# Differential causal attention with gated feed-forward block and residual add

A Trainium2 kernel in raw Bass, and a series of changes to it. Each change is traced through the code, then its result is given.

The kernel runs five engine programs over one 1024-token block, ordered only by counted semaphores. PE projects queries, keys and values, forms score tiles in PSUM, and accumulates probabilities times `v_all` into `ps` bank 6, one half of 512 queries of one head group at a time. ACT evaluates activations, Pool zeroes causal strips of `probs` and prepares constants, and DVE transposes each finished half out of bank 6 with `take`, normalises it and forms the difference of the two branches. A gated FFN with FP8 operands runs partly before and partly beside attention, with its results passing through bank 7 and `ffn`. A norm bound sets `flag`, which selects an extra pass, `maxima`, when a fixed softmax shift would not be safe.

## The inputs

The reference program's inputs, by name, type and shape:

~~~text
L0_attn_x: float32 [1, 1024, 256]
L0_attn_Wqkv: float32 [256, 768]
L0_attn_Wproj: float32 [256, 256]
L0_attn_lambda_q1: float32 [8]
L0_attn_lambda_k1: float32 [8]
L0_attn_lambda_q2: float32 [8]
L0_attn_lambda_k2: float32 [8]
L0_ffn_w_gating: float32 [2, 256, 1024]
L0_ffn_w_linear: float32 [1024, 256]
~~~

## The kernel

This version passes the check below. Parts that the changes do not touch are left out, as marked.

~~~python
import math
from contextlib import ExitStack
import concourse.bass as bass
from concourse import mybir
ALU = mybir.AluOpType
ACT = mybir.ActivationFunctionType
AX_X = mybir.AxisListType.X
F32 = mybir.dt.float32
BF16 = mybir.dt.bfloat16
FP8 = mybir.dt.float8e4
I32 = mybir.dt.int32
F32R = mybir.dt.float32r
P = 128
T = 1024
C = 256
TB = T // P
KC = C // P
HEADS = 16
DK = 8
DV = 16
HG = 4
J = 4
BR = 2
GROUPS = HG * BR
HID = 1024
HC = HID // P
HALF = 512
NPART = 3
VW = DV + 1
RING = 4
EPS = 1e-5
LAMBDA_INIT = 0.8 - 0.6 * math.exp(-0.3)
SCALE = 1.0 / math.sqrt(DK)
NEG = -3.0e38
MARGIN = 1.02
SAFE = 40.0
MINOR = P // 2
def diagonal(at, a, c):
    b, d = a + 1, c + 1
    return [(at, b, FULL, b * P, MINOR), (at + 64, d, FULL, d * P, MINOR),
            (at + 128, b, EARLY, b * P + MINOR, MINOR), (at + 128, a, EARLY, a * P, MINOR),
            (at + 192, d, EARLY, d * P + MINOR, MINOR), (at + 192, c, EARLY, c * P, MINOR),
            (at + 256, a, FULL, a * P + MINOR, MINOR), (at + 320, c, FULL, c * P + MINOR, MINOR)]
FULL, EARLY = 0, 1
CHUNKS = [
# ... lines 46 to 63 left out
MASKED = (0, 7, 9, 11)
OPENS = ((0, 0), (2, 1), (8, 1), (10, 1))
CLOSES = ((2, 0), (8, 0), (10, 0), (16, 0))
NC = len(CHUNKS)
PAIRS = GROUPS // 2
ALL = PAIRS * NC
ITEMS = ALL * J
STARTS = list(range(0, ITEMS // 2, 3)) + [ITEMS // 2] + list(range(ITEMS // 2 + 2, ITEMS, 3)) + [ITEMS]
UNITS = len(STARTS) - 1
BRANCH = UNITS // 2
KEPT = 6
STACKS = 4
QK_UNITS = [(0, 0), (1, 0), (0, 1), (1, 1), (2, 0), (3, 0), (2, 1), (3, 1)]
FFN = [(h, c) for h in range(2) for c in range(HC)]
PAIR = [2, 3, 0, 1, 2, 3, 0, 1, 2, 0, 1, 3, 0, 1, 2, 3]
QK_BANK = (4, 5, 0, 1)
NORM_BANK = (7, 4, 2, 3)
WARM_UP = 18
Y_BANK = (7, 7, 5, 5, 0, 1, 2, 3)
V_AT = {0: (2,), 1: (3,), 2: (4,), 3: (5,), 4: (6,), 5: (7,)}
QK_AT = {8: (4, 0, 0, 512), 13: (4, 1, 0, 512), 21: (5, 0, 0, 512), 25: (5, 1, 0, 512), 29: (6, 0, 0, 512),
         32: (6, 1, 0, 512), 37: (7, 0, 0, 512), 39: (7, 1, 0, 512)}
NORM_AT = {17: 0, 28: 1, 35: 2, 42: 3}
DOWN_AT = {47: (0, 0, 8), 50: (1, 0, 8), 54: (2, 0, 8), 58: (3, 0, 8), 62: (4, 0, 8), 66: (5, 0, 8), 70: (6, 0, 8),
           74: (7, 0, 8)}
LATER = {20: 6, 26: 6, **{k: 4 for k in range(57, 63)}, 63: 3, 64: 3, 65: 3, 66: 2, 67: 2}
def unit_of(item):
    return max(n for n in range(UNITS) if STARTS[n] <= item)
def last_unit(k):
    return unit_of(k * J + J - 1)
def due(k):
    return last_unit(k) + LATER.get(k, 5)
def ends(g):
    return last_unit(g // 2 * NC + (8, 16)[g % 2])
def begins(g):
    return unit_of((g // 2 * NC + (0, 8)[g % 2]) * J)
def masks_until(k):
    return 2 * (k // NC * len(MASKED) + MASKED.index(k % NC) + 1)
class Own:
    def __init__(self, eng, sem):
        self.eng, self.sem, self.n = eng, sem, 0
    def mark(self, ins):
        ins.then_inc(self.sem, 1)
        self.n += 1
    def wait(self):
        self.eng.wait_ge(self.sem, self.n)
    def step(self, ins):
        self.mark(ins)
        self.wait()
def diff_attention_ffn_kernel(nc, x, w_qkv, w_proj, lq1, lk1, lq2, lk2, w_gating, w_linear, out):
    x_rows = x[0].rearrange("(i m p) c -> p i m c", m=4, p=MINOR)
    out_rows = out[0].rearrange("(i m p) c -> p i m c", m=4, p=MINOR)
    halves = ((0, slice(0, 4, 3)), (MINOR, slice(1, 3)))
    with ExitStack() as ctx:
        def sb(name, shape, dt):
            return ctx.enter_context(nc.sbuf_tensor(name, shape, dt))
        def sem(name):
            return ctx.enter_context(nc.semaphore(name))
        ps = ctx.enter_context(nc.psum_tensor("ps", [P, 8, HALF], F32))
# ... lines 123 to 125 left out
        def early(words):
            at = taken[0]
            taken[0] += words
            assert taken[0] <= KEPT * J * HALF
            return arena[:, at:at + words]
        w_gate = early(2 * KC * HID).rearrange("p (g k h) -> p g k h", g=2, k=KC)
        w_lin = early(HC * C).rearrange("p (c n) -> p c n", c=HC)
        xn = early(TB * C).rearrange("p (b c) -> p b c", b=TB)
        early(T)
        early(T)
        early(T)
        gated = early(T).bitcast(BF16).rearrange("p (r n) -> p r n", r=RING)
        y = arena[:, 4 * T:6 * T].rearrange("p (b c) -> p b c", b=TB)
        full = arena[:, 0:2 * T].rearrange("p (i t) -> p i t", i=2)
        k_one = arena[:, 2 * T:3 * T]
        max_rest = arena[0:HG * J, 3 * T:5 * T].rearrange("p (a t) -> p a t", a=2)
        max_now = arena[:, 6 * T:6 * T + TB * J].rearrange("p (b j) -> p b j", b=TB)
        max_all = arena[:, 7 * T:7 * T + TB * HG * J].rearrange("p (b j) -> p b j", b=TB)
        max_junk = arena[:, 5 * T:6 * T].bitcast(BF16).rearrange("p (a t) -> p a t", a=2)
        area8 = sb("area8", [P, 16 * T], FP8)
# ... lines 146 to 156 left out
        fin = xn_t[:, :, :].rearrange("p k t -> p (k t)").rearrange("p (b g d) -> p b g d", b=32, g=HG)
        x_sb = sb("x_sb", [P, TB, C], F32)
        w_p = sb("w_p", [P, 2, C], F32)
        ffn = sb("ffn", [P, TB // 2, HALF], BF16)
        parts = sb("parts", [P, 4, 2, T], F32R)
        parts_f32 = parts[:, :, :, :].bitcast(F32)
# ... lines 163 to 165 left out
        k_st = sb("k_st", [P, STACKS, T], F32R)
        v_all = sb("v_all", [P, 2, HG, TB, J * VW], F32)
        ident = sb("ident", [P, P], F32)
        picks = sb("picks", [P, BR, P], BF16)
        stats = sb("stats", [P, TB, 6], F32)
        mean_var = sb("mean_var", [P, TB, 2], F32)
        rstd = sb("rstd", [P, 3, TB], F32)
        lam_in = sb("lam_in", [P, 4, DK], F32)
        lam_w = sb("lam_w", [P, 16], F32)
# ... lines 175 to 186 left out
        m_dram = nc.dram_tensor("m_parts", [BR, HG * J, NPART, T], BF16, kind="Internal").ap()
        x_in = [sem(f"x_in{b}") for b in range(TB // 2)]
        wq_in, wg_in, wl_in, wp_in, lam_in_s = (sem(n) for n in (
            "wq_in", "wg_in", "wl_in", "wp_in", "lam_in_s"))
        ident_set, causal_set, v_ones, ones_set, picks_set = (sem(n) for n in (
            "ident_set", "causal_set", "v_ones", "ones_set", "picks_set"))
        dve_own, pool_own, dve_general0, dve_went_on = (sem(n) for n in (
            "dve_own", "pool_own", "dve_general0", "dve_went_on"))
        dve_general = [dve_general0, sem("dve_general1")]
        var_ready, root_ready, xn_ready, xt_ready, xt_out, x8_ready = (sem(n) for n in (
            "var_ready", "root_ready", "xn_ready", "xt_ready", "xt_out", "x8_ready"))
        qk_ready, hi_ready, low_ready, v_ready, v_out, early_out, zeros_set = (sem(n) for n in (
            "qk_ready", "hi_ready", "low_ready", "v_ready", "v_out", "early_out", "zeros_set"))
        w8_ready, wl8_ready, up_ready, gelu_ready, hidden_ready, down_ready, ffn_out, res_ready = (sem(n) for n in (
            "w8_ready", "wl8_ready", "up_ready", "gelu_ready", "hidden_ready", "down_ready", "ffn_out", "res_ready"))
        dots_ready, lam_exp = sem("dots_ready"), sem("lam_exp")
        squared, norms_ready, norms_taken = (sem(n) for n in ("squared", "norms_ready", "norms_taken"))
        round_ready, round_taken = sem("round_ready"), sem("round_taken")
        flag_ready, shift_ready = sem("flag_ready"), sem("shift_ready")
# ... lines 206 to 209 left out
        m_in = [[sem(f"m_in{br}_{s}") for s in range(2)] for br in range(BR)]
        scores_ready, exp_done, masked = sem("scores_ready"), sem("exp_done"), sem("masked")
        o_ready, o_taken = sem("o_ready"), sem("o_taken")
        ms_ready, rms_ready, out_t_ready, y_ready, y_added, y_copied, y_out = (sem(n) for n in (
# ... lines 214 to 216 left out
        def _(sp):
            for i in (0, 2):
                for p0, rows in halves:
                    sp.dma_start(x_sb[p0:p0 + MINOR, 2 * i:2 * i + 2, :], x_rows[:, i, rows, :]).then_inc(x_in[i], 16)
            for k in range(KC):
                sp.dma_start(w_q[:, k, :], w_qkv[k * P:(k + 1) * P, :]).then_inc(wq_in, 16)
# ... lines 223 to 233 left out
            def stack(g):
                br, hg = g // HG, g % HG
                for c in range(4):
                    sp.dma_start(q_st[c:P:4, g % STACKS, :].bitcast(F32),
                                 parts_f32[32 * hg:32 * hg + 32, 2 * br, c % 2, :]).then_inc(st_in[g], 16)
                    sp.dma_start(k_st[c:P:4, g % STACKS, :].bitcast(F32),
                                 parts_f32[32 * hg:32 * hg + 32, 2 * br + 1, c // 2, :]).then_inc(st_in[g], 16)
            def maxima(g):
                br, hg = g // HG, g % HG
                for j in range(J):
                    sp.dma_start(m_now[32 * j:32 * j + NPART, g % 2, :], m_dram[br, hg * J + j]
                                 ).then_inc(m_in[br][g % 2], 16)
            def second(i):
                sp.wait_ge(scores_ready, ends(i) + 1)
                sp.wait_ge(low_ready, 8)
                stack(HG + i)
# ... lines 250 to 269 left out
            with sp.If(large2 == 1):
                sp.wait_ge(max_split[1], 1)
                sp.dma_start(m_dram[1], max_parts).then_inc(m_written[1], 16)
                sp.wait_ge(m_written[1], 16)
                for g in range(HG, GROUPS):
                    if g >= HG + 2:
                        sp.wait_ge(scores_ready, ends(g - 2) + 1)
                    maxima(g)
            for n, b in enumerate((0, 2, 4)):
                sp.wait_ge(y_added, n + 1)
                if b == 4:
                    sp.wait_ge(y_copied, 1)
                for p0, rows in halves:
                    sp.dma_start(out_rows[:, b // 2, rows, :], y[p0:p0 + MINOR, b:b + 2, :]).then_inc(y_out, 16)
            sp.wait_ge(y_added, 4)
            for p0, rows in ((0, 3), (MINOR, 2)):
                sp.dma_start(out_rows[:, 3, rows, :], y[p0:p0 + MINOR, 7, :]).then_inc(y_out, 16)
            sp.wait_ge(y_out, 16 * 10)
        @block.gpsimd
        def _(pool):
            own = Own(pool, pool_own)
            own.step(pool.memset(ident[:, :], 0.0))
            pool.affine_select(out=ident[:, :], in_=ident[:, :], pattern=[[-1, P]], compare_op=ALU.not_equal,
                               fill=1.0, base=0, channel_multiplier=1).then_inc(ident_set, 1)
            pool.memset(v_all[:, FULL, :, :, :].rearrange("p g b (j w) -> p (g b j) w", j=J)[:, :, DV:DV + 1], 1.0
                        ).then_inc(v_ones, 1)
            own.step(pool.memset(v_all[:, EARLY, :, :, :], 0.0))
            pool.sem_inc(zeros_set, 1)
            own.step(pool.memset(picks[:, :, :], 0.0))
            for br in range(BR):
                v = picks[:, br, :].rearrange("p (c g s j) -> p c g s j", c=4, g=HG, s=BR)[:, :, :, br, :]
                own.step(pool.memset(v, 1.0))
                own.step(pool.affine_select(out=v, in_=v, pattern=[[0, 4], [-J * DK, HG], [-DK, J]],
                                            compare_op=ALU.is_ge, fill=0.0, base=0, channel_multiplier=1))
                pool.affine_select(out=v, in_=v, pattern=[[0, 4], [J * DK, HG], [DK, J]], compare_op=ALU.is_ge,
                                   fill=0.0, base=DK - 1, channel_multiplier=-1).then_inc(picks_set, 1)
            def square_of(u):
                i, h = QK_UNITS[u]
                cols = slice(h * HALF, (h + 1) * HALF)
                pool.wait_ge(hi_ready, u + 1)
                pool.tensor_tensor(squares[:, i, cols], parts_f32[:, i, 0, cols], parts_f32[:, i, 0, cols], ALU.mult
                                   ).then_inc(squared, 1)
                pool.wait_ge(squared, u + 1)
            pool.wait_ge(wg_in, 64)
            for k in range(KC):
                for g in range(2):
                    pool.tensor_copy(w_gate8[:, g, k, :], w_gate[:, g, k, :], saturate=False).then_inc(w8_ready, 1)
            pool.wait_ge(wl_in, 16)
            pool.tensor_copy(w_lin8, w_lin, saturate=False).then_inc(wl8_ready, 1)
            pool.memset(ones[:, :], 1.0).then_inc(ones_set, 1)
            own.step(pool.memset(causal[:, :, :], 0.0))
            own.step(pool.memset(causal[0:MINOR, 0, T - MINOR:T], NEG))
            own.step(pool.memset(causal[MINOR:P, 1, T - P:T - MINOR], NEG))
            for p0 in (0, MINOR):
                own_half = causal[p0:p0 + MINOR, :, T - P + p0:T - P + p0 + MINOR]
                own.step(pool.affine_select(out=own_half, in_=own_half, pattern=[[0, 2], [-1, MINOR]],
                                            compare_op=ALU.is_ge, fill=NEG, base=0, channel_multiplier=1))
            pool.sem_inc(causal_set, 1)
            def mask(k):
                at = k % KEPT * J
                pool.wait_ge(exp_done, last_unit(k) + 1)
                for p0, first in ((0, 0), (MINOR, P)):
                    strips = probs[p0:p0 + MINOR, at:at + J, first:first + 4 * MINOR].rearrange(
                        "p j (s u) -> p j s u", s=4)
                    pool.affine_select(out=strips, in_=strips, pattern=[[0, J], [0, 4], [1, MINOR]],
                                       compare_op=ALU.is_ge, fill=0.0, base=0, channel_multiplier=-1
                                       ).then_inc(masked, 1)
                    pool.wait_ge(masked, masks_until(k) - (p0 == 0))
            def residual(b):
                pool.wait_ge(ffn_out, b + 1)
                both = x_sb[:, 2 * b:2 * b + 2, :].rearrange("p b c -> p (b c)")
                pool.tensor_tensor(both, both, ffn[:, b, :], ALU.add).then_inc(res_ready, 1)
                pool.wait_ge(res_ready, b + 1)
            for k in range(ALL):
                if k % NC not in MASKED:
                    continue
                if k in (11, 24):
                    square_of((4, 6)[(11, 24).index(k)])
                mask(k)
                if k in (17, 28):
                    square_of((5, 7)[(17, 28).index(k)])
                if k in (41, 43, 51, 58):
                    residual((41, 43, 51, 58).index(k))
        @block.scalar
        def _(act):
            for i in (1, 3):
                for p0, rows in halves:
                    act.dma_start(x_sb[p0:p0 + MINOR, 2 * i:2 * i + 2, :], x_rows[:, i, rows, :]).then_inc(x_in[i], 16)
            def root(h):
                act.wait_ge(var_ready, h + 1)
                act.activation(rstd[:, 1, 4 * h:4 * h + 4], rstd[:, 0, 4 * h:4 * h + 4], ACT.Sqrt).then_inc(root_ready, 1)
            def turned(h):
                act.wait_ge(xt_ready, h + 1)
                for k in range(KC):
                    act.activation(xn_t[:, k, h * HALF:(h + 1) * HALF], ps[:, 2 * h + k, :], ACT.Copy
                                   ).then_inc(xt_out, 1)
            def upper(u):
                i, h = QK_UNITS[u]
                act.wait_ge(qk_ready, u + 1)
                act.activation(parts[:, i, 0, h * HALF:(h + 1) * HALF], ps[:, QK_BANK[u], :], ACT.Copy
                               ).then_inc(hi_ready, 1)
            def square_of(u):
                i, h = QK_UNITS[u]
                cols = slice(h * HALF, (h + 1) * HALF)
                act.wait_ge(hi_ready, u + 1)
                act.activation(squares[:, i, cols], parts_f32[:, i, 0, cols], ACT.Square).then_inc(squared, 1)
            root(0)
            turned(0)
# ... lines 378 to 385 left out
            for b in range(2):
                act.activation(v_all[:, FULL, :, b, :].rearrange("p g (j w) -> p g j w", j=J)[:, :, :, 0:DV],
                               ps[:, 6, b * C:(b + 1) * C].rearrange("p (g j d) -> p g j d", g=HG, j=J),
                               ACT.Copy).then_inc(v_out, 1)
            for u in (2, 3):
                upper(u)
# ... lines 392 to 415 left out
            act.wait_ge(y_copied, 2)
            for p0, rows in ((0, 0), (MINOR, 1)):
                act.dma_start(out_rows[:, 3, rows, :], y[p0:p0 + MINOR, 6, :]).then_inc(y_out, 16)
        def bound(dve, own, br):
            most, bounds_t = norm_most[:, br, :], bounds[:, 1, :]
            own.step(dve.tensor_tensor(most[:, 4:5], most[:, 0:1], most[:, 1:2], ALU.add))
            own.step(dve.tensor_scalar(bounds[:, 0, :], most[:, 4:5].broadcast_to([P, 32]), -0.5 * MARGIN, None,
                                       ALU.mult))
            own.step(dve.transpose(bounds_t, bounds[:, 0, :]))
            own.step(dve.tensor_reduce(shift[:, br, 0, :], bounds_t, AX_X, ALU.min))
            own.step(dve.tensor_scalar(most[0:1, 5:6], shift[0:1, br, 0, :], -SAFE / SCALE, -1.0, ALU.is_ge, ALU.mult))
            dve.tensor_scalar(flag[0:1, br:br + 1], most[0:1, 5:6], 1.0, None, ALU.add).then_inc(flag_ready, 1)
            dve.tensor_scalar(shift[:, br, 1, :], shift[:, br, 0, :], SCALE, -SAFE, ALU.mult, ALU.max
                              ).then_inc(shift_ready, 1)
        @block.vector
        def _(dve):
            own = Own(dve, dve_own)
            def stats_of(h):
                for b in range(4 * h, 4 * h + 4):
                    dve.wait_ge(x_in[b // 2], 32)
                    own.mark(dve.bn_stats(stats[:, b, :], x_sb[:, b, :]))
                own.wait()
                for b in range(4 * h, 4 * h + 4):
                    own.mark(dve.bn_aggr(mean_var[:, b, :], stats[:, b, :]))
                own.wait()
                dve.tensor_scalar(rstd[:, 0, 4 * h:4 * h + 4], mean_var[:, 4 * h:4 * h + 4, 1], EPS, None, ALU.add
                                  ).then_inc(var_ready, 1)
# ... lines 443 to 451 left out
            def rest(u, bank):
                i, h = QK_UNITS[u]
                cols = slice(h * HALF, (h + 1) * HALF)
                dve.wait_ge(hi_ready, u + 1)
                dve.tensor_tensor(parts[:, i, 1, cols], ps[:, bank, :], parts_f32[:, i, 0, cols], ALU.subtract
                                  ).then_inc(low_ready, 1)
            def x_to_fp8(h):
                dve.wait_ge(xt_out, (h + 1) * KC)
                dve.tensor_copy(x8[:, :, h * HALF:(h + 1) * HALF], xn_t[:, :, h * HALF:(h + 1) * HALF],
                                saturate=False).then_inc(x8_ready, 1)
            def most_of(u):
                dve.wait_ge(norms_ready, u + 1)
                dve.tensor_reduce(norm_most[:, 0, u:u + 1], ps[:, NORM_BANK[u], :], AX_X, ALU.max
                                  ).then_inc(norms_taken, 1)
            def longest(br):
                for i in range(2):
                    own.step(dve.tensor_tensor(norm_most[:, br, i:i + 1], norm_most[:, br, i:i + 1],
                                               norm_most[:, br, i + 2:i + 3], ALU.max))
            x_to_fp8(0)
            rest(0, QK_BANK[0])
            rest(1, QK_BANK[1])
            most_of(0)
            x_to_fp8(1)
            rest(2, QK_BANK[2])
            most_of(1)
            rest(3, QK_BANK[3])
            most_of(2)
            most_of(3)
            for n, (h, c) in enumerate(FFN):
                dve.wait_ge(gelu_ready, n + 1)
                dve.tensor_tensor(hidden[:, c, h * HALF:(h + 1) * HALF], ps[:, 2 * PAIR[n] + 1, :],
                                  gated[:, n % RING, :], ALU.mult, saturate=False).then_inc(hidden_ready, 1)
                if n == 4:
                    dve.wait_ge(norms_taken, 4)
                    longest(0)
                    bound(dve, own, 0)
                if n == 9:
                    dve.wait_ge(lam_in_s, 64)
                    for m in range(2):
                        dve.tensor_tensor_reduce(out=lam_junk[:, m, :], in0=lam_in[:, 2 * m, :],
                                                 in1=lam_in[:, 2 * m + 1, :], scale=1.0, scalar=0.0, op0=ALU.mult,
                                                 op1=ALU.add, accum_out=lam_w[:, m:m + 1]).then_inc(dots_ready, 1)
            def maxima(br):
                mine = Own(dve, dve_general[br])
                dve.wait_ge(causal_set, 1)
                dve.wait_ge(wl8_ready, 1)
                if br == 0:
                    dve.wait_ge(hidden_ready, len(FFN))
                else:
                    dve.wait_ge(exp_done, BRANCH)
                    dve.wait_ge(o_taken, 2 * HG)
                    dve.wait_ge(round_taken, 4)
                    dve.wait_ge(low_ready, 8)
                for i in range(2):
                    dve.tensor_tensor(full[:, i, :], parts_f32[:, 2 * br + i, 0, :], parts_f32[:, 2 * br + i, 1, :],
                                      ALU.add).then_inc(full_ready[br], 1)
                dve.wait_ge(full_ready[br], 2)
                dve.sem_inc(row_taken[br], 2)
                with dve.Fori(0, HG) as i:
                    for j in range(J):
                        dve.tensor_scalar(k_one, full[:, 1, :], picks[:, 0, bass.ds(i * (BR * J) + j, 1)],
                                          None, ALU.mult).then_inc(one_ready[br], 1)
                        for b in range(TB):
                            w = j * TB + b
                            keys = P * (b + 1)
                            dve.wait_ge(row_scores[br], i * (J * TB) + w + 1)
                            dve.wait_ge(row_taken[br], i * (J * TB) + w + 1)
                            dve.sem_inc(dve_went_on, 1)
                            dve.tensor_tensor_reduce(
                                out=max_junk[:, w % 2, 0:keys],
                                in0=ps[:, 2 * (w % 2):2 * (w % 2) + 2, :].rearrange("p b n -> p (b n)")[:, 0:keys],
                                in1=causal[:, b % 2, T - keys:T], scale=1.0, scalar=NEG, op0=ALU.add, op1=ALU.max,
                                accum_out=max_now[:, b, j:j + 1]).then_inc(row_taken[br], 1)
                    dve.wait_ge(row_taken[br], i * (J * TB) + J * TB + 2)
                    dve.tensor_copy(max_all[:, :, bass.ds(i * J, J)], max_now[:, :, :]).then_inc(max_ready[br], 1)
                dve.wait_ge(max_t[br], 1)
                high = ps[0:HG * J, 4:6, :].rearrange("p b n -> p (b n)")
                mine.step(dve.tensor_scalar(max_rest[:, 0, :], high, -1.0, None, ALU.mult))
                mine.step(dve.tensor_copy(max_parts[:, 0, :], max_rest[:, 0, :]))
                mine.step(dve.tensor_tensor(max_rest[:, 1, :], max_rest[:, 0, :], max_parts[:, 0, :], ALU.subtract))
                mine.step(dve.tensor_copy(max_parts[:, 1, :], max_rest[:, 1, :]))
                dve.tensor_tensor(max_parts[:, 2, :], max_rest[:, 1, :], max_parts[:, 1, :], ALU.subtract
                                  ).then_inc(max_split[br], 1)
# ... lines 535 to 537 left out
            def take(g, h):
                dve.wait_ge(o_ready, 2 * g + h + 1)
                dve.transpose(o_t[:, h, :, :].rearrange("p b w -> p (b w)"), ps[:, 6, :]).then_inc(o_taken, 1)
            def divide(g, h):
                b = slice(16 * h, 16 * h + 16)
                attn = attn1[:, g, b, :] if g < HG else attn2
                dve.wait_ge(o_taken, 2 * g + h + 1)
                own.step(dve.reciprocal(r_sum[:, b], o_t[:, h, :, DV]))
                own.step(dve.tensor_tensor(attn, o_t[:, h, :, 0:DV],
                                           r_sum[:, b].unsqueeze(2).broadcast_to([P, 16, DV]), ALU.mult))
            ms, root, ms_sum, u = (newton[:, n, :] for n in range(4))
            def difference(i, h):
                b, s = slice(16 * h, 16 * h + 16), slice(32 * i + 16 * h, 32 * i + 16 * h + 16)
                take(HG + i, h)
                divide(HG + i, h)
                own.step(dve.scalar_tensor_tensor(attn1[:, i, b, :], attn2, neg_lam[:, 0:1], attn1[:, i, b, :],
                                                  ALU.mult, ALU.add))
                own.step(dve.tensor_tensor(square, attn1[:, i, b, :], attn1[:, i, b, :], ALU.mult))
                own.step(dve.tensor_reduce(ms_sum[:, s], square, AX_X, ALU.add))
                f = 1.0 / (1.0 - LAMBDA_INIT) ** 2
                return dve.tensor_scalar(ms[:, s], ms_sum[:, s], f / DV, EPS * f, ALU.mult, ALU.add)
            def inverse_root(s):
                own.step(dve.tensor_scalar(halved[:, s], ms.bitcast(I32)[:, s], 1, None, ALU.logical_shift_right))
                own.step(dve.tensor_scalar(root.bitcast(I32)[:, s], halved[:, s], -1.0, float(0x5F3759DF),
                                           ALU.mult, ALU.add))
                for _ in range(3):
                    own.step(dve.scalar_tensor_tensor(ms_sum[:, s], root[:, s], -0.5, root[:, s], ALU.mult, ALU.mult))
                    own.step(dve.tensor_tensor(u[:, s], ms_sum[:, s], ms[:, s], ALU.mult))
                    own.step(dve.scalar_tensor_tensor(root[:, s], u[:, s], 1.5, root[:, s], ALU.add, ALU.mult))
            def scale_by_root(i, b):
                n = b.stop - b.start
                s = slice(32 * i + b.start, 32 * i + b.stop)
                own.step(dve.tensor_tensor(fin[:, b, i, :], attn1[:, i, b, :],
                                           root[:, s].unsqueeze(2).broadcast_to([P, n, DV]), ALU.mult))
            def turn_back(p, h):
                dve.transpose(out_t[:, p, h * HALF:(h + 1) * HALF],
                              fin[:, 16 * h:16 * h + 16, 2 * p:2 * p + 2, :].rearrange("p b g d -> p b (g d)")
                              ).then_inc(out_t_ready, 1)
            def values_in(b):
                dve.wait_ge(v_ready, b // 2 + 1)
                for e in range(2):
                    dve.tensor_copy(v_all[:, FULL, :, b + e, :].rearrange("p g (j w) -> p g j w", j=J)[:, :, :, 0:DV],
                                    ps[:, 7 - (b // 2 + 1) % 2, e * C:(e + 1) * C].rearrange(
                                        "p (g j d) -> p g j d", g=HG, j=J)).then_inc(v_out, 1)
            def early_values(b):
                dve.wait_ge(v_out, b + 4)
                for p0 in (0, MINOR):
                    first = b + p0 // MINOR
                    dve.tensor_copy(v_all[p0:p0 + MINOR, EARLY, :, first:first + 3:2, :],
                                    v_all[p0:p0 + MINOR, FULL, :, first:first + 3:2, :]).then_inc(early_out, 1)
            def split(u):
                i, h = QK_UNITS[u]
                dve.wait_ge(qk_ready, u + 1)
                dve.tensor_copy(parts[:, i, 0, h * HALF:(h + 1) * HALF], ps[:, 7, :]).then_inc(hi_ready, 1)
                rest(u, 7)
            def norm_round(r):
                dve.wait_ge(round_ready, r + 1)
                dve.tensor_reduce(norm_most[:, 1, r:r + 1], ps[:, 7, :], AX_X, ALU.max).then_inc(round_taken, 1)
            def down(b):
                dve.wait_ge(down_ready, b + 1)
                dve.tensor_copy(ffn[:, b, :], ps[:, 7, :]).then_inc(ffn_out, 1)
            def keep(i, h):
                take(i, h)
                divide(i, h)
            values_in(2)
            early_values(0)
            values_in(4)
            values_in(6)
            early_values(4)
            dve.wait_ge(lam_exp, 1)
            own.step(dve.tensor_tensor(lam_w[:, 4:5], lam_w[:, 3:4], lam_w[:, 2:3], ALU.subtract))
            own.step(dve.tensor_scalar(neg_lam[:, :], lam_w[:, 4:5], -LAMBDA_INIT, None, ALU.add))
            keep(0, 0)
            split(4)
            keep(0, 1)
            norm_round(0)
            keep(1, 0)
            split(5)
            keep(1, 1)
            norm_round(1)
            keep(2, 0)
            split(6)
            norm_round(2)
            take(2, 1)
            split(7)
            divide(2, 1)
            take(3, 0)
            norm_round(3)
            dve.wait_ge(round_taken, 4)
            longest(1)
            bound(dve, own, 1)
            divide(3, 0)
            keep(3, 1)
            dve.wait_ge(flag_ready, 2)
            with dve.If(dve.value_load(flag[0:1, 1:2], min_val=0, max_val=1) == 1):
                maxima(1)
            def add(b):
                dve.wait_ge(res_ready, b // 2 + 1)
                dve.wait_ge(y_ready, b // 2 + 1)
                dve.tensor_tensor(y[:, b:b + 2, :].rearrange("p b c -> p (b c)"), ps[:, Y_BANK[b], :],
                                  x_sb[:, b:b + 2, :].rearrange("p b c -> p (b c)"), ALU.add).then_inc(y_added, 1)
            all_of, first, last = slice(0, 32), slice(0, 16), slice(16, 32)
            down(0)
            own.step(difference(0, 0))
            down(1)
            own.step(difference(0, 1))
            own.step(difference(1, 0))
            down(2)
            own.step(difference(1, 1))
            down(3)
            own.step(difference(2, 0))
            inverse_root(slice(0, 64))
            scale_by_root(0, all_of)
            scale_by_root(1, all_of)
            turn_back(0, 0)
            turn_back(0, 1)
            own.step(difference(2, 1))
            own.step(difference(3, 0))
            inverse_root(slice(64, 112))
            scale_by_root(2, all_of)
            scale_by_root(3, first)
            turn_back(1, 0)
            difference(3, 1).then_inc(ms_ready, 1)
            dve.wait_ge(rms_ready, 1)
            own.step(dve.reciprocal(root[:, 112:128], u[:, 112:128]))
            scale_by_root(3, last)
            turn_back(1, 1)
            add(0)
            add(2)
            for b in (5, 7):
                dve.wait_ge(y_ready, b - 1)
                dve.tensor_copy(y[:, b, :], ps[:, Y_BANK[b], 0:C]).then_inc(y_added, 1)
        @block.tensor
        def _(pe):
            pe.wait_ge(ident_set, 1)
            def transposes(h):
                for b in range(4 * h, 4 * h + 4):
                    pe.wait_ge(xn_ready, b + 1)
                    for k in range(KC):
                        ins = pe.transpose(ps[:, 2 * h + k, (b % 4) * P:(b % 4 + 1) * P],
                                           xn[:, b, k * P:(k + 1) * P], ident[:, :])
                ins.then_inc(xt_ready, 1)
            for _ in range(WARM_UP):
                pe.matmul(ps[:, 7, 0:P], ident[:, :], ident[:, :], start=True, stop=True)
            def queries_keys(u, bank, k, at, wide):
                i, h = QK_UNITS[u]
                return pe.matmul(ps[:, bank, at:at + wide], w_q[:, k, i * P:(i + 1) * P],
                                 xn_t[:, k, h * HALF + at:h * HALF + at + wide], start=(k == 0 and at == 0), stop=(k == KC - 1),
                                 skip_group_check=True)
            def project_values(b, bank):
                for k in range(KC):
                    ins = pe.matmul(ps[:, bank, (b % 2) * C:(b % 2 + 1) * C], xn_t[:, k, b * P:(b + 1) * P],
                                    w_q[:, k, 2 * C:3 * C], start=(k == 0), stop=(k == KC - 1))
                if b % 2 == 1:
                    ins.then_inc(v_ready, 1)
            def norms(u, bank):
                i, h = QK_UNITS[u]
                return pe.matmul(ps[:, bank, :], picks[:, i // 2, :], squares[:, i, h * HALF:(h + 1) * HALF],
                                 start=True, stop=True)
            def unit(u):
                h = QK_UNITS[u][1]
                for k in range(KC):
                    pe.wait_ge(xt_out, h * KC + k + 1)
                    ins = queries_keys(u, QK_BANK[u], k, 0, HALF)
                ins.then_inc(qk_ready, 1)
            def norms_of(u):
                pe.wait_ge(squared, u + 1)
                norms(u, NORM_BANK[u]).then_inc(norms_ready, 1)
            transposes(0)
# ... lines 707 to 721 left out
            for n, (h, c) in enumerate(FFN):
# ... lines 723 to 726 left out
                elif n == 1:
                    pe.wait_ge(v_out, 2)
                elif n == 2:
                    norms_of(3)
# ... lines 731 to 740 left out
            def beside(n):
                for b in V_AT.get(n, ()):
                    if n == 0:
                        pe.wait_ge(hidden_ready, len(FFN))
                    if b >= 6:
                        pe.wait_ge(v_out, 4)
                    project_values(b, 7 - (b // 2 + 1) % 2)
                if n in QK_AT:
                    u, k, at, wide = QK_AT[n]
                    if n == min(QK_AT):
                        pe.wait_ge(v_out, TB)
                    elif k == 0:
                        pe.wait_ge(round_taken, u - 4)
# ... lines 754 to 756 left out
                if n in NORM_AT:
                    r = NORM_AT[n]
                    pe.wait_ge(squared, 4 + r + 1)
                    pe.wait_ge(low_ready, 4 + r + 1)
                    norms(4 + r, 7).then_inc(round_ready, 1)
# ... lines 762 to 773 left out
            def row_maxima(br):
                pe.wait_ge(full_ready[br], 2)
                with pe.Fori(0, HG) as i:
                    for j in range(J):
                        pe.wait_ge(one_ready[br], i * J + j + 1)
                        for b in range(TB):
                            w = j * TB + b
                            pe.wait_ge(row_taken[br], i * (J * TB) + w + 1)
                            for h in range(b // 4 + 1):
                                n = min(HALF, P * (b + 1) - h * HALF)
# ... lines 784 to 786 left out
                pe.wait_ge(max_ready[br], HG)
                for b in range(TB):
                    ins = pe.transpose(ps[0:HG * J, 4 + b // 4, (b % 4) * P:(b % 4 + 1) * P], max_all[:, b, :],
                                       ident[:, :])
# ... lines 791 to 811 left out
                    for h in heads:
                        if p < len(h):
                            ins = score(*h[p], general)
                ins.then_inc(scores_ready, 1)
            def score(g, j, bank, piece, general):
                at, kb, part, q0, wide = piece
                rows, queries = slice(32 * j, 32 * j + 32), slice(q0, q0 + wide)
                keys = MINOR if part == EARLY and kb % 2 == 0 else P
                out = ps[0:keys, bank, at:at + wide]
                ins = pe.matmul(out, k_st[rows, g % STACKS, kb * P:kb * P + keys], q_st[rows, g % STACKS, queries],
                                start=True, stop=not general)
                if general:
                    rows = slice(32 * j, 32 * j + NPART)
                    ins = pe.matmul(out, ones[rows, 0:keys], m_now[rows, g % 2, queries], start=False, stop=True)
                return ins
            def values(k, part):
                c, slot = k % NC, k % KEPT * J
                gi, h, pieces = CHUNKS[c][part]
                g = 2 * (k // NC) + gi
                if c in MASKED:
                    pe.wait_ge(masked, masks_until(k))
                else:
                    pe.wait_ge(exp_done, last_unit(k) + 1)
                if k == 0:
                    pe.wait_ge(v_ones, 1)
                    pe.wait_ge(zeros_set, 1)
                    pe.wait_ge(v_out, 6)
                    pe.wait_ge(early_out, 2)
                if k == 2 and part == 1:
                    pe.wait_ge(v_out, TB)
                if k == 7:
                    pe.wait_ge(early_out, 4)
                first = (c, part) in OPENS
                if first and (g, h) != (0, 0):
                    pe.wait_ge(o_taken, 2 * g + h)
                for at, kb, of, q0, wide in pieces:
                    for j in range(J):
                        ins = pe.matmul(ps[32 * j:32 * j + VW, 6, q0 % HALF:q0 % HALF + wide],
                                        v_all[:, of, g % HG, kb, VW * j:VW * j + VW], probs[:, slot + j, at:at + wide],
                                        start=first, stop=False, skip_group_check=True)
                    first = False
                if (c, part) in CLOSES:
                    ins.then_inc(o_ready, 1)
            def project(b, p):
                alone = b >= 4
                at = 0 if alone else b % 2 * C
                ins = pe.matmul(ps[:, Y_BANK[b], at:at + C], out_t[:, p, b * P:(b + 1) * P], w_p[:, p, :],
                                start=(p == 0 and at == 0), stop=(p == 1), skip_group_check=True)
                if p == 1 and (alone or b % 2 == 1):
                    ins.then_inc(y_ready, 1)
            def residual(b):
                pe.matmul(ps[:, Y_BANK[b], 0:C], ident[:, :], x_sb[:, b, :], start=False, stop=False,
                          skip_group_check=True)
            def values_due(n, first, end):
                for k in range(first, end):
                    for part in range(len(CHUNKS[k % NC])):
                        if due(k) + part == n:
                            values(k, part)
            def attention(br, general):
# ... lines 871 to 877 left out
                for n in range(n0, n0 + BRANCH):
# ... lines 879 to 881 left out
                    if n == UNITS - 1:
                        pe.wait_ge(wp_in, 16 * 8)
                        pe.wait_ge(ffn_out, TB // 2)
                        pe.wait_ge(out_t_ready, 2)
                        for b in (0, 1):
                            project(b, 0)
            def ending():
# ... lines 889 to 893 left out
                for b in range(4):
                    project(b, 1)
                pe.wait_ge(res_ready, TB // 2)
                for b in range(4, TB):
                    project(b, 0)
                    residual(b)
                pe.wait_ge(out_t_ready, 4)
                for b in range(4, TB):
                    project(b, 1)
            def second_branch(general):
                attention(1, general)
                ending()
# ... lines 906 to 924 left out
_INS = ["L0_attn_x", "L0_attn_Wqkv", "L0_attn_Wproj", "L0_attn_lambda_q1", "L0_attn_lambda_k1",
        "L0_attn_lambda_q2", "L0_attn_lambda_k2", "L0_ffn_w_gating", "L0_ffn_w_linear"]
def kernel(**inputs):
# ... lines 928 to 932 left out
    for name in _INS:
        a = np.ascontiguousarray(inputs[name])
        arrays[name] = a
        args.append(nc.dram_tensor(name, a.shape, mybir.dt.from_np(a.dtype), kind="ExternalInput").ap())
    out = nc.dram_tensor("out", (1, T, C), F32, kind="ExternalOutput").ap()
# ... lines 938 to 941 left out
~~~

## The check

Each version is built for the chip and then run in the instruction-level simulator with its race detector on. The run must end, and the outputs must be finite and agree with the reference within bounds. A version can fail by a data race (a PSUM bank conflict among them), a semaphore race, a deadlock, NaN or inf, wrong values, a read of memory that it has not written, or a refusal by the build. The simulator fills memory that was never written with NaN and refuses most reads of bytes that still belong to an earlier tile.

## Change 1, to the kernel above

~~~diff
--- before.py
+++ after.py
@@ -835,7 +835,7 @@
                 if k == 0:
                     pe.wait_ge(v_ones, 1)
                     pe.wait_ge(zeros_set, 1)
-                    pe.wait_ge(v_out, 6)
+                    pe.wait_ge(v_out, 4)
                     pe.wait_ge(early_out, 2)
                 if k == 2 and part == 1:
                     pe.wait_ge(v_out, TB)
~~~

The change lowers the `v_out` count that PE awaits in `values` at `k == 0` from 6 to 4. Two things are to be checked: whether every `v_all` block that chunk 0 multiplies is written once `v_out` is 4 and `early_out` is 2, and whether `values_in(4)` has finished reading `ps` bank 6 before the first `values` matmul writes that bank.

`v_out` rises once per block: ACT's `for b in range(2)` gives counts 1 and 2 for blocks 0 and 1, and `values_in(2)` gives 3 and 4 for blocks 2 and 3. `early_values(0)` then writes `EARLY` of blocks 0 to 3 and lifts `early_out` to 2. Chunk 0 belongs to the first half, whose 512 queries see only blocks 0 to 3; the second half opens at `(2, 1)` under its own `pe.wait_ge(v_out, TB)`. The operands are written.

`values_in(b)` reads bank `7 - (b // 2 + 1) % 2`, which is 7 for b = 2 and 6 for b = 4. DVE runs `values_in(4)` after `early_values(0)`, and its two copies raise counts 5 and 6. At `k == 0` the `o_taken` wait is skipped, and `masked`, `v_ones` and `zeros_set` come from Pool. Counts 4 and 2 therefore cover DVE only through `early_values(0)`.

The first `values` matmul writes bank 6 while `values_in(4)` still reads it. The Trainium skill (PSUM — Partial Sum Buffer) says that such colliding reads return wrong data.

Verdict: it fails with a data race.

Result: the version failed with a data race.

~~~text
PsumBankConflict: PSUM bank conflict (core 0): PE WRITE(ps) and the earlier DVE READ(ps) both use PSUM bank 6, partitions 0-31, and nothing orders them: the earlier instruction is DVE instruction #73 and engine PE is only synchronized with DVE instructions through #71. Two engines may not access one 2048-byte PSUM bank within the same 32-partition quadrant at the same time, reads included and whether or not their bytes overlap (here partitions 0-127 on DVE and 0-16 on PE): the bank is one single-ported RAM per partition and the hardware does not arbitrate. On trn2 the NEFF runs to completion and NRT reports TRAINIUM_NC_ERROR_TYPE_PSUM_COLLISION (NRT_EXEC_COMPLETED_WITH_ERR, code 1004), a colliding read can return corrupted data and a colliding Activation or DVE write is mostly dropped; measured for every pairing of a PE write, an Activation read or write and a DVE read or write in one block, clean across quadrants and across banks. Order the two with a semaphore wait, or put them on different banks. (neuron-cc's scheduler fences such pairs, in a pass concourse does not run; Tile serializes the accesses to each PSUM bank.)
[cut]
~~~

## Change 2, to the kernel above

~~~diff
--- before.py
+++ after.py
@@ -309,7 +309,6 @@
                 pool.wait_ge(hi_ready, u + 1)
                 pool.tensor_tensor(squares[:, i, cols], parts_f32[:, i, 0, cols], parts_f32[:, i, 0, cols], ALU.mult
                                    ).then_inc(squared, 1)
-                pool.wait_ge(squared, u + 1)
             pool.wait_ge(wg_in, 64)
             for k in range(KC):
                 for g in range(2):
~~~

The change removes Pool's wait on `squared` at the end of its `square_of`, so Pool goes on without awaiting its own product. Two things are to be checked: whether `squared` reaching `4 + r + 1` still means that the `squares` columns read by `norms(4 + r, 7)` are written, and whether no later Pool instruction touches bytes of `squares` or `parts` that the unfinished product still uses.

Pool calls `square_of` for units 4, 5, 6 and 7 in that order, at k = 11, 17, 24 and 28. The first waits for `hi_ready` 5 from `split(4)`, which DVE runs after `most_of(3)`, so after `norms_of(3)` saw `squared` 4. Counts 5 to 8 are thus Pool's, each carried by its `tensor_tensor` and raised on completion. All four products use the same eight cores, and each core is FIFO, so 4 + r + 1 still means that the columns of `norms(4 + r, 7)` are written.

The products write `squares` at (2, 0), (3, 0), (2, 1) and (3, 1), which are disjoint. Later Pool work touches `probs` in `mask`, and `x_sb` and `ffn` in `residual`. A product keeps cores 4-7 on partitions 64-127, which `mask`'s second select also covers, but between them stands the wait on the first select's `masked`. The Trainium skill (GPSIMD Engine Reference) says that an instruction completes when all eight cores have answered, idle ones by a dummy request. That wait therefore covers the product too.

Verdict: it passes the check.

Result: the version passed the check.

## Change 3, to the kernel above

~~~diff
--- before.py
+++ after.py
@@ -293,8 +293,8 @@
                                fill=1.0, base=0, channel_multiplier=1).then_inc(ident_set, 1)
             pool.memset(v_all[:, FULL, :, :, :].rearrange("p g b (j w) -> p (g b j) w", j=J)[:, :, DV:DV + 1], 1.0
                         ).then_inc(v_ones, 1)
-            own.step(pool.memset(v_all[:, EARLY, :, :, :], 0.0))
-            pool.sem_inc(zeros_set, 1)
+            pool.memset(v_all[MINOR:P, EARLY, :, 0:TB:2, :], 0.0).then_inc(zeros_set, 1)
+            pool.memset(v_all[0:MINOR, EARLY, :, 1:TB:2, :], 0.0).then_inc(zeros_set, 1)
             own.step(pool.memset(picks[:, :, :], 0.0))
             for br in range(BR):
                 v = picks[:, br, :].rearrange("p (c g s j) -> p c g s j", c=4, g=HG, s=BR)[:, :, :, br, :]
~~~

The change replaces the memset of the whole `EARLY` part of `v_all` with two half-partition memsets over alternate blocks, each incrementing `zeros_set`, without the wait between. Two things are to be checked: whether the two memsets and the `early_values` copies together write every `EARLY` byte that `values` reads, and whether PE's `wait_ge(zeros_set, 1)`, with its other waits, orders both memsets before those reads.

`early_values(0)` and `early_values(4)` write `EARLY` blocks 0, 2, 4, 6 on partitions 0-63 and 1, 3, 5, 7 on 64-127. The new memsets write the even blocks on 64-127 and the odd blocks on 0-63, in all groups and columns. Every `EARLY` byte is written.

PE waits for one of two `zeros_set` counts, but chunk 0 also waits for `masked` 2. Pool reaches `mask(0)` only after `own.step(pool.memset(picks[:, :, :], 0.0))`, a 128-partition instruction queued behind both memsets and awaited. The reads are ordered.

The fault lies inside Pool's queue. The `v_ones` memset spans 128 partitions and no wait follows it. Pool deals partitions to its Q7 cores in sixteens from the start partition, so core 4 writes 64-79 there. The next memset starts at `MINOR`, so core 0 writes 64-79. The Trainium skill (GPSIMD Engine Reference) says that consecutive Pool instructions are no barrier between cores. The bytes differ, yet two cores write the same sixteen partitions unordered. The `picks` memset repeats the fault later in the queue.

Verdict: it fails with a data race.

Result: the version failed with a data race.

~~~text
RaceCondition: Serialization hazard (Pool instruction with Q7 core 4 writing SBUF partitions 64-79 then Pool instruction with Q7 core 0 writing SBUF partitions 64-79): the earlier instruction is Pool instruction #8 and engine Pool is only synchronized with Pool instructions through #5 when the current instruction issues; two Q7 cores both reading, or both writing, the same 16 SBUF partitions at the same time can corrupt data and hang the Pool engine (seen on trn2 hardware). Make the Pool engine wait for the earlier instruction's completion before it issues the current one.
Earlier instruction:
I-283 :  PL Memset out=[dt.float32@v_all_set+16:[[4352, 128], [17, 128]]] mode=Const constant=1065353216  update:S[v_ones]++1
Current instruction:
[cut]
~~~

## Change 4, to the kernel above

~~~diff
--- before.py
+++ after.py
@@ -334,7 +334,6 @@
                     pool.affine_select(out=strips, in_=strips, pattern=[[0, J], [0, 4], [1, MINOR]],
                                        compare_op=ALU.is_ge, fill=0.0, base=0, channel_multiplier=-1
                                        ).then_inc(masked, 1)
-                    pool.wait_ge(masked, masks_until(k) - (p0 == 0))
             def residual(b):
                 pool.wait_ge(ffn_out, b + 1)
                 both = x_sb[:, 2 * b:2 * b + 2, :].rearrange("p b c -> p (b c)")
~~~

The change removes Pool's wait on `masked` after each `affine_select` in `mask`, leaving the increments in place. Two things are to be checked: whether the two selects of one `mask` call, and those of later calls not ordered by `exp_done`, touch disjoint bytes of `probs`, and whether `masked` reaching `masks_until(k)` still means that both selects of chunk `k` are complete before `values` reads them.

One call's two selects work on partitions 0-63 and 64-127, so they share no byte of `probs`. Calls 0, 7, 9 and 11 start at slots 0, 4, 12 and 20. Every select spans 64 partitions and, with partitions dealt in sixteens from the start partition, runs on Q7 cores 0-3, each of which is FIFO.

Each select carries its own increment, raised on completion, and all pass the same cores in order. Count `masks_until(9)` = 6 still means that six selects are done, so PE reads finished strips.

What decides is the next Pool instruction. At k = 11 `square_of(4)` precedes `mask(11)`. In `mask(9)`'s second select core 0 serves partitions 64-79; in the 128-partition product core 4 serves them. Only `pool.wait_ge(hi_ready, u + 1)`, count 5, stands between. `split(4)` raises it after unit 4's projection, at 13 in `QK_AT`, and `keep(0, 0)`, whose half needs no mask but `mask(0)`; PE awaits `mask(9)` at `due(9)` = 18. Nothing holds core 4 until core 0 has finished, so two cores read the same sixteen partitions unordered, a race although the bytes differ.

Verdict: it fails with a data race.

Result: the version failed with a data race.

~~~text
RaceCondition: Serialization hazard (Pool instruction with Q7 core 0 reading SBUF partitions 64-79 then Pool instruction with Q7 core 4 reading SBUF partitions 64-79): the earlier instruction is Pool instruction #33 and engine Pool is only synchronized with Pool instructions through #29 when the current instruction issues; two Q7 cores both reading, or both writing, the same 16 SBUF partitions at the same time can corrupt data and hang the Pool engine (seen on trn2 hardware). Make the Pool engine wait for the earlier instruction's completion before it issues the current one.
Earlier instruction:
[cut]
~~~
